# A change to a kernel

A Trainium2 kernel in raw Bass. Each change is traced through the code before it is run; then its result is given, and at the end why.

## The inputs

The reference program's inputs, by name, type and shape:

~~~text
x: float32 [8, 128, 256]
ctx_2048: float32 [8, 128, 256]
mask_BxSxS2_ff0: float32 [8, 128, 128]
mask_BxS2_bk0: bool [8, 128]
g_xattn: float32 [4]
g_ffn: float32 [4]
L0_xattn_ssm_kernel: float32 [16, 256]
L0_xattn_D: float32 [16]
L0_ffn_router_w: float32 [32, 256]
L0_ffn_e_bias: float32 [32]
L0_ffn_W_gate: float32 [32, 256, 128]
L0_ffn_W_up: float32 [32, 256, 128]
L0_ffn_W_down: float32 [32, 128, 256]
L0_ffn_shared_gate: float32 [256, 256]
L0_ffn_shared_up: float32 [256, 256]
L0_ffn_shared_down: float32 [256, 256]
L1_xattn_Wq: float32 [256, 256]
L1_xattn_bq: float32 [256]
L1_xattn_Wkv: float32 [256, 512]
L1_xattn_bkv: float32 [512]
L1_xattn_Wp: float32 [256, 256]
L1_xattn_bp: float32 [256]
L1_ffn_router_w: float32 [16, 256]
L1_ffn_router_bias: float32 [16]
L1_ffn_Wu: float32 [16, 256, 128]
L1_ffn_Wg: float32 [16, 256, 128]
L1_ffn_Wd: float32 [16, 128, 256]
L1_ffn_Su: float32 [1, 256, 256]
L1_ffn_Sg: float32 [1, 256, 256]
L1_ffn_Sd: float32 [1, 256, 256]
L2_xattn_Wq: float32 [256, 256]
L2_xattn_bq: float32 [256]
L2_xattn_Wk: float32 [256, 256]
L2_xattn_bk: float32 [256]
L2_xattn_Wv: float32 [256, 256]
L2_xattn_bv: float32 [256]
L2_ffn_gate_w: float32 [1024, 256]
L2_ffn_gate_b: float32 [1024]
L2_ffn_val_w: float32 [1024, 256]
L2_ffn_val_b: float32 [1024]
L2_ffn_out_w: float32 [256, 1024]
L2_ffn_out_b: float32 [256]
L3_ffn_Wg: float32 [256, 8]
L3_ffn_w1: float32 [8, 256, 1024]
L3_ffn_w2: float32 [8, 1024, 256]
~~~

## The kernel

This version passes the check below. Parts that the changes do not touch are left out, as marked.

~~~python
from contextlib import ExitStack
import concourse.bass as bass
from concourse import mybir
P = 128
NT = 8
T = P * NT
D = 256
DC = D // P
LN_EPS = 1e-5
MAGIC = 12582912.0
F32 = mybir.dt.float32
BF16 = mybir.dt.bfloat16
F16 = mybir.dt.float16
# ... lines 14 to 17 left out
AX = mybir.AxisListType
ARENA = 25 * 1024
class Chain:
    def __init__(self, eng, sem):
        self.eng, self.sem, self.n = eng, sem, 0
# ... lines 23 to 25 left out
    def wait(self):
        self.eng.wait_ge(self.sem, self.n)
    def step(self, ins):
        self.mark(ins)
        self.wait()
def build(nc, A, out):
    ctx = ExitStack()
    sems = {}
    def sem(name):
        if name not in sems:
            sems[name] = ctx.enter_context(nc.semaphore(name))
        return sems[name]
    def sb(name, shape, dt=F32):
        return ctx.enter_context(nc.sbuf_tensor(name, shape, dt))
    with ctx:
        psum = ctx.enter_context(nc.psum_tensor("psum", [P, 8 * 512], F32))
        bank = [psum[:, i * 512:(i + 1) * 512] for i in range(8)]
        x = sb("x", [P, NT, D])
        xn = sb("xn", [P, NT, D])
        xnT = sb("xnT", [P, DC, T])
        ctok = sb("ctok", [P, NT, D])
# ... lines 47 to 52 stand in the diff
        tg = sb("tg", [P, 8])
        stats = sb("stats", [P, NT, 6])
        mv = sb("mv", [P, NT, 2])
# ... lines 56 to 59 left out
        arena = sb("arena", [P, ARENA])
        wring = sb("wring", [P, 10 * 1024])
        class Region:
            def __init__(self, buf, size):
                self.buf, self.at, self.size = buf, 0, size
            def f32(self, *shape):
                n = 1
                for s in shape:
                    n *= s
                v = self.buf[:, self.at:self.at + n]
                self.at += n
                assert self.at <= self.size, self.at
                return shaped(v, shape)
            def bf16(self, *shape):
                n = 1
                for s in shape:
                    n *= s
                words = (n + 1) // 2
                v = self.buf[:, self.at:self.at + words].bitcast(BF16)
# ... lines 79 to 84 stand in the diff
            names = "abcd"[:len(shape)]
            return v.rearrange(f"p ({' '.join(names)}) -> p {' '.join(names)}",
                               **{m: s for m, s in zip(names[1:], shape[1:])})
# ... lines 88 to 103 left out
        def ln_vector(dve, seq, k):
# ... lines 105 to 109 left out
            nc.vector.tensor_scalar(var_eps[:], mv[:, :, 1], LN_EPS, None, ALU.add).then_inc(sem("var_ready"), 1)
# ... lines 111 to 115 left out
            for t in range(NT):
                nc.vector.tensor_scalar(xn[:, t, :], x[:, t, :], mv[:, t, 0:1], rstd[:, t:t + 1],
                                        ALU.subtract, ALU.mult).then_inc(sem("xn_ready"), 1)
# ... lines 119 to 127 left out
        def evacuate_T(act, dst, blocks, ready, k):
            for half in range(2):
                for c in range(DC):
                    act.wait_ge(blocks, 4 * k + 2 * half + c + 1)
                    nc.scalar.copy(dst[:, c, half * 512:(half + 1) * 512], bank[2 * half + c][:]).then_inc(ready, 1)
# ... lines 133 to 152 left out
        z = r.f32(DC, T)
        kpad = sb("kpad", [H0, P + L])
        dcol = sb("dcol", [H0, 1])
        kpad_dram = nc.dram_tensor("kpad_dram", [H0, P + L], F32)
        def l0x_sync(sp):
# ... lines 158 to 165 stand in the diff
            act.dma_start(gates[:, 0:4], A["g_xattn"].rearrange("(o n) -> o n", o=1).to_broadcast([P, 4])).then_inc(sem("gates_loaded"), 16)
            act.dma_start(gates[:, 4:8], A["g_ffn"].rearrange("(o n) -> o n", o=1).to_broadcast([P, 4])).then_inc(sem("gates_loaded"), 16)
            act.wait_ge(sem("gates_loaded"), 32)
            nc.scalar.activation(tg[:], gates[:], ACT.Tanh).then_inc(sem("tg_ready"), 1)
            evacuate_T(act, cT, sem("cT_blocks"), sem("cT_ready"), 0)
            def copy_cTr():
                for half in range(2):
                    for c in range(DC):
                        act.wait_ge(sem("cTr_blocks"), 2 * half + c + 1)
                        nc.scalar.copy(cTr[:, c, half * 512:(half + 1) * 512], bank[4 + 2 * half + c]).then_inc(sem("cTr_ready"), 1)
            ln_scalar(act, 0, copy_cTr)
        def l0x_gpsimd(pool):
# ... lines 178 to 180 left out
            nc.gpsimd.memset(kpad[:, :], 0.0).then_inc(sem("pool_consts"), 1)
            nc.gpsimd.memset(flip, 0.0).then_inc(sem("pool_consts"), 1)
            pool.wait_ge(sem("pool_consts"), 5)
            nc.gpsimd.affine_select(out=ident[:], in_=ident[:], compare_op=ALU.not_equal, fill=1.0, base=0,
                                    pattern=[[-1, P]], channel_multiplier=1).then_inc(sem("ident_ready"), 1)
            nc.gpsimd.affine_select(out=identb[:], in_=identb[:], compare_op=ALU.not_equal, fill=1.0, base=0,
                                    pattern=[[-1, P]], channel_multiplier=1).then_inc(sem("ident_ready"), 1)
            nc.gpsimd.affine_select(out=flip, in_=flip, compare_op=ALU.not_equal, fill=1.0, base=-(P - 1),
                                    pattern=[[1, P]], channel_multiplier=1).then_inc(sem("ident_ready"), 1)
            pool.dma_start(kpad[:, P:P + L], A["ssm"]).then_inc(sem("ssm_loaded"), 16)
            pool.dma_start(dcol[:], A["ssm_d"]).then_inc(sem("ssm_loaded"), 16)
            pool.wait_ge(sem("ssm_loaded"), 32)
            nc.gpsimd.tensor_tensor(kpad[:, P:P + 1], kpad[:, P:P + 1], dcol[:], ALU.add).then_inc(sem("kpad_ready"), 2)
# ... lines 194 to 202 left out
        def l0x_tensor(pe):
# ... lines 204 to 207 left out
            for half in range(2):
                for c in range(DC):
                    nc.tensor.matmul(bank[4 + 2 * half + c], flip, cT[:, c, half * 512:(half + 1) * 512], start=True,
# ... lines 211 to 217 stand in the diff
                pe.wait_ge(sem("kv_ready"), DC * (h + 1))
                if h >= 2:
# ... lines 220 to 230 left out
        def l0x_vector(dve, seq):
            ln_vector(dve, seq, 0)
            dve.wait_ge(sem("xnT_ready"), 4)
            for h in range(H0):
# ... lines 235 to 244 left out
                nc.vector.tensor_reduce(
                    z.rearrange("p c (b s) -> p (c b) s", b=NT)[:, :, h * HD0:(h + 1) * HD0],
                    prod[:, s].rearrange("p c (b j i) -> p (c b) j i", b=NT, j=HD0),
                    AX.X, ALU.add).then_inc(sem("z_ready"), 1)
# ... lines 249 to 292 left out
            def sem(self, what):
                return sem(f"moe_{what}")
            def wait(self, eng, what, n):
                eng.wait_ge(self.sem(what), n + self.before.get(what, 0))
# ... lines 297 to 302 left out
                sp.wait_ge(sem("small_consts"), 1)
# ... lines 304 to 313 left out
                pe.wait_ge(sem("small_consts"), 2)
# ... lines 315 to 408 left out
        class Dense:
# ... lines 410 to 413 left out
            def sem(self, what):
                return sem(f"dense_{what}")
            def wait(self, eng, what, n):
                per_chunk = 4 if what in ("down_done", "x_added") else 2
                eng.wait_ge(self.sem(what), n + per_chunk * self.earlier)
# ... lines 419 to 442 left out
                        last.then_inc(self.sem("down_done"), 1)
# ... lines 444 to 457 left out
            def vector(self, dve, seq):
                def up(m):
                    for half in range(2):
                        u = 2 * m + half
                        self.wait(dve, "silu_done", u + 1)
                        if m >= 2:
                            self.wait(dve, "down_done", 4 * (m - 2) + 2 * half + 2)
                        nc.vector.tensor_tensor(self.hid[:, m % 2, half * 512:(half + 1) * 512], self.scratch[:, half, :],
                                                bank[2 * half + 1][:], ALU.mult).then_inc(self.sem("h_ready"), 1)
                def down(m):
                    for v in range(4 * m, 4 * m + 4):
# ... lines 469 to 472 left out
                        self.wait(dve, "down_done", v + 1)
                        if v >= 4:
                            self.wait(dve, "x_added", v - 3)
                        if self.scale is None:
                            nc.vector.scalar_tensor_tensor(x[:, t:t + 2, :].rearrange("p a d -> p (a d)"), bank[4 + v % 4][:],
                                                           tg[:, self.gate:self.gate + 1],
                                                           x[:, t:t + 2, :].rearrange("p a d -> p (a d)"),
                                                           ALU.mult, ALU.add).then_inc(self.sem("x_added"), 1)
# ... lines 481 to 499 left out
        bp2 = sb("bp2", [P, D])
        bv4 = sb("bv4", [P, D])
        before = sb("before", [P, P], BF16)
        rw0 = sb("rw0", [P, DC, 32])
        ebias = sb("ebias", [P, 32])
        SH0 = sb("sh0", [P, 2, 768])
        E0, K0, C0, NG0, TOPG = 32, 4, 40, 8, 3
# ... lines 507 to 521 left out
        sh_hid = r.f32(2, T)
# ... lines 523 to 526 left out
        exp_hT = r.f32(2, C0)
        y0 = r.f32(E0, D)
# ... lines 529 to 540 stand in the diff
        def l0f_sync2(sp):
            moe0.load_rows_sync(sp)
            with sp.Fori(1, E0 // RING0) as it:
                for s in range(RING0):
                    sp.wait_ge(sem("w0_used"), (it - 1) * RING0 + s + 1)
                    sp.dma_start(w0[:, s, :], A["l0_experts"][bass.ds(it * RING0 + s, 1)].rearrange("o p n -> p (o n)"))\
                      .then_inc(sem(f"ring_loaded{s}"), 16)
        def l0f_gpsimd(pool):
            nc.gpsimd.memset(zeros[:], 0.0).then_inc(sem("small_consts"), 1)
# ... lines 550 to 559 stand in the diff
            moe0.scatter_gpsimd(pool)
            moe0.gather_gpsimd(pool)
# ... lines 562 to 568 stand in the diff
                                            start=(c == 0), stop=(c == DC - 1))
            last.then_inc(sem("router0_done"), 1)
# ... lines 571 to 575 left out
            with pe.Fori(0, E0 // RING0) as it:
                def up(s):
                    e = it * RING0 + s
                    pe.wait_ge(sem(f"ring_loaded{s}"), (it + 1) * 16)
# ... lines 580 to 587 left out
                def turn(s):
                    e = it * RING0 + s
                    pe.wait_ge(sem("h0_ready"), e + 1)
                    if s >= 2:
                        pe.wait_ge(sem("hT0_ready"), e - 1)
                    nc.tensor.transpose(bank[4 + s % 2][:, 0:P], exp_h[:, s % 2, :], ident[:]).then_inc(sem("h0_turned"), 1)
# ... lines 594 to 607 left out
                pe.wait_ge(sem("y0_ready"), it * RING0 + RING0)
        def l0f_scalar(act):
            ln_scalar(act, 1)
            act.wait_ge(sem("router0_done"), 1)
            nc.scalar.activation(scores0.rearrange("p t e -> p (t e)"), bank[4][:, 0:NT * E0], ACT.Sigmoid).then_inc(sem("scores0_ready"), 1)
# ... lines 613 to 615 left out
            with act.Fori(0, E0 // RING0) as it:
                for s in range(RING0 + 2):
# ... lines 618 to 623 left out
                    if s >= 2:
                        act.wait_ge(sem("w0_used"), e - 1)
                        nc.scalar.copy(y0[0:C0, bass.ds(e - 2, 1), :].rearrange("p o d -> p (o d)"), bank[2 + s % 2][0:C0, 0:D])\
                          .then_inc(sem("y0_ready"), 1)
                act.wait_ge(sem("y0_ready"), it * RING0 + RING0)
                act.dma_start(moe0.y_dram[bass.ds(it * RING0 * C0, RING0 * C0), :].rearrange("(e c) d -> c e d", c=C0),
                              y0[0:C0, bass.ds(it * RING0, RING0), :]).then_inc(moe0.sem("y_stored"), 16)
# ... lines 631 to 637 stand in the diff
            m = biased.rearrange("p t (g m) -> p (t g) m", m=GE)
            hi1, lo1, hi2, lo2, top, mid, low, second = gtmp
# ... lines 640 to 643 left out
            seq.mark(nc.vector.tensor_tensor(top, hi1, hi2, ALU.max))
# ... lines 645 to 665 left out
            with dve.Fori(0, E0 // RING0) as it:
                def slots(s):
                    nc.vector.tensor_copy(exp_x[:, s % 4], moe0.rowsT[:, :, bass.ds((it * RING0 + s) * C0, C0)]).then_inc(sem("exp_x_ready"), 1)
# ... lines 669 to 695 left out
        H2, HD2 = 16, 16
        ROWS = 64
# ... lines 698 to 702 left out
        bv2 = sb("bv2", [P, DC])
        sv2 = sb("sv2", [P, DC])
# ... lines 705 to 711 stand in the diff
        zs2 = r.f32(H2, NT)
        rz2 = r.f32(H2, NT)
        nmax2 = r.f32(H2 * NT)
        bias2 = r.f32(H2 * NT)
        qz2_words = arena[:, r.at:r.at + H2 // 2 * T].rearrange("p (a n) -> p a n", a=2)
        qz2 = r.bf16(2, H2 // 2, T)
        rv = Region(wring, 10 * 1024)
        rv.at = RING0 * 768
# ... lines 720 to 724 left out
        rv = Region(wring, RING0 * 768)
        kf2 = rv.f32(NT, D)
        ka2 = rv.bf16(NT, H2, ROWS)
        overlay = r.at
        qf2 = r.f32(NT, D)
# ... lines 730 to 759 stand in the diff
                             (bqk2[:, 0, :], A["l1_bq"].rearrange("(o n) -> o n", o=1).to_broadcast([P, D])),
                             (bqk2[:, 1, :], A["l1_bkv"][0:D].rearrange("(o n) -> o n", o=1).to_broadcast([P, D])),
                             (bv2[:], A["l1_bv"]),
                             (bp2[0:1, :], A["l1_bp"].rearrange("(o n) -> o n", o=1))):
# ... lines 764 to 786 stand in the diff
                eng.wait_ge(sem("qT2_ready"), n + 1 - H2 // 2)
        def l1x_values_tensor(pe):
# ... lines 789 to 796 left out
        def l1x_tensor(pe):
# ... lines 798 to 804 left out
            def turn_pairs(src, numbers):
                for n in numbers:
# ... lines 807 to 811 left out
                    last.then_inc(sem("qkT2_blocks"), 1)
# ... lines 813 to 825 left out
                    last.then_inc(sem("v2_blocks"), 1)
            pe.wait_ge(sem("pads2_ready"), 1)
# ... lines 828 to 870 stand in the diff
                ps = bank[4 + t // 2][:, t % 2 * D:(t % 2 + 1) * D]
                nc.tensor.matmul(ps, first_row[:], bp2[:], start=True, stop=False)
                for c in range(DC):
                    last = nc.tensor.matmul(ps, oT2[:, c, t * P:(t + 1) * P], wp2[:, c, :], start=False, stop=(c == DC - 1))
                if t % 2:
                    last.then_inc(sem("proj2_done"), 1)
        def l1x_values_scalar(act):
            act.wait_ge(sem("l1x_loaded"), L1X_LOADS)
            for f in range(DC):
                for half in range(2):
                    act.wait_ge(sem("v2_done"), 2 * f + half + 1)
                    nc.scalar.activation(vT2[:, f, half * 512:(half + 1) * 512], bank[2 * f + half], ACT.Identity,
                                         bias=bv2[:, f:f + 1]).then_inc(sem("vf2_ready"), 1)
        def l1x_scalar(act):
            kd = kf2.rearrange("p t (h d) -> p (t h) d", h=H2)
            ka = ka2.rearrange("p t h r -> p (t h) r")
            for i in range(2):
                act.wait_ge(sem("kd2_ready"), i + 1)
                nc.scalar.copy(ka[:, :, i * HD2:(i + 1) * HD2], kd).then_inc(sem("ka2_high"), 1)
            def copy_pairs(numbers):
                for n in numbers:
                    act.wait_ge(sem("qkT2_blocks"), n + 1)
                    if n < H2 // 2:
                        nc.scalar.copy(kT2[:, n, :], bf(4 + n % 4)).then_inc(sem("qkT2_ready"), 1)
                    else:
                        nc.scalar.copy(qz2[0:ROWS, 0, n % 8, :], bf(4 + n % 4)[0:ROWS]).then_inc(sem("qkT2_ready"), 1)
            ln_scalar(act, 2, lambda: copy_pairs(range(4)))
            copy_pairs(range(4, H2 // 2))
            for b in range(2):
                act.wait_ge(sem("v2_blocks"), b + 1)
                nc.scalar.copy(v2[:, 4 * b:4 * b + 4, :].rearrange("p t d -> p (t d)"), bf(b)).then_inc(sem("v2_ready"), 1)
            copy_pairs(range(H2 // 2, H2))
            def exp(n):
# ... lines 904 to 923 stand in the diff
                    nc.scalar.activation(oT2[:, c, half * 512:(half + 1) * 512], bank[2 * half + c], ACT.Copy,
                                         scale=sv2[:, c:c + 1]).then_inc(sem("oT2_ready"), 1)
        def l1x_values_vector(dve, seq):
            dve.wait_ge(sem("vf2_ready"), 4)
            seq.step(nc.vector.tensor_reduce(sv2[:], vT2, AX.X, ALU.max, apply_absolute_value=True))
# ... lines 929 to 933 left out
            nc.vector.tensor_scalar(vi2, vT2, MAGIC, None, ALU.subtract).then_inc(sem("vi2_ready"), 1)
        def take2(dve, seq, j, dst, first, n, banks=4):
# ... lines 936 to 940 left out
            nc.vector.engine_nop().then_inc(sem("qkf2_ready"), banks)
# ... lines 942 to 976 left out
        def l1x_vector(dve, seq):
            ln_vector(dve, seq, 2)
            for half in range(2):
# ... lines 980 to 985 left out
                nc.vector.tensor_copy(qa2[:, four, :, 0:3 * HD2].rearrange("p t h (a d) -> p (t h) a d", a=3),
                                      bcast(qf.rearrange("p t (h d) -> p (t h) d", h=H2), 2, 3)).then_inc(sem("qa2_ready"), 1)
            for n in range(H2):
                if n >= H2 // 2:
                    dve.wait_ge(sem("qkT2_blocks"), n + 1)
                    nc.vector.tensor_copy(qz2[ROWS:P, 1, n % 8, :], bf(4 + n % 4)[ROWS:P]).then_inc(sem("qT2_ready"), 1)
# ... lines 992 to 1023 stand in the diff
                    seq.wait()
                    tile_stats(seq, (2 * b - 2, 2 * b - 1))
                dve.wait_ge(sem("proj2_done"), b + 1)
                seq.mark(nc.vector.scalar_tensor_tensor(x[:, 2 * b:2 * b + 2, :].rearrange("p a d -> p (a d)"), bank[4 + b],
                                                        tg[:, 1:2], x[:, 2 * b:2 * b + 2, :].rearrange("p a d -> p (a d)"),
                                                        ALU.mult, ALU.add))
            seq.wait()
            tile_stats(seq, (NT - 2, NT - 1))
        def small_softmax_vector(dve, seq, n, E, ps, shifted, probs, mx, total):
# ... lines 1033 to 1035 left out
            nc.vector.tensor_tensor(shifted, lg, bcast(mx, 2, E), ALU.subtract).then_inc(sem("router_shifted"), 1)
# ... lines 1037 to 1040 left out
        def small_softmax_scalar(act, n, shifted, probs):
            act.wait_ge(sem("router_shifted"), n)
            nc.scalar.activation(probs, shifted, ACT.Exp).then_inc(sem("router_exp"), 1)
# ... lines 1044 to 1049 left out
        E3, N3 = 16, 18
        rw3 = sb("rw3", [P, DC, E3])
        rbias3 = sb("rbias3", [P, E3])
# ... lines 1053 to 1063 left out
        W3 = 10 * 1024 // 768
        w3_at = [(RING0 + s) % W3 for s in range(W3)]
        def w3(m):
            a = w3_at[m % W3] * 768
            return wring[:, a:a + 768]
        def loaded3(pe, m):
            slot = w3_at[m % W3]
            pe.wait_ge(sem(f"ring_loaded{slot}"), 16 * (m // W3 + 1 + (E0 // RING0 if slot < RING0 else 0)))
        def scale3(m, t):
# ... lines 1073 to 1092 stand in the diff
        def l1f_scalar(act):
            ln_scalar(act, 3)
            small_softmax_scalar(act, 1, shifted3, probs3)
            dense3.scalar(act)
# ... lines 1097 to 1103 stand in the diff
                                             bcast(rbias3[:], 1, NT), ALU.add))
            top_mask(seq, val3, top3, rep3, E3, 2, mix3)
            seq.step(nc.vector.tensor_tensor(mix3, mix3, probs3, ALU.mult))
# ... lines 1107 to 1113 stand in the diff
        wx4 = SH0[:].rearrange("p m n -> p (m n)").rearrange("p (j c n) -> p j c n", j=3, c=DC)
        bqk4 = sb("bqk4", [P, 2, DC])
        HID = 4 * D
        r = Region(arena, ARENA)
        r.at = 19 * 1024
# ... lines 1119 to 1141 left out
        class Attention:
            def __init__(self, name, gate, q, k, v, earlier):
                self.name, self.gate, self.q, self.k, self.v, self.earlier = name, gate, q, k, v, earlier
            def sem(self, what):
                return sem(f"attn_{what}")
            def wait(self, eng, what, n):
                per_run = NT if what in ("p_ready", "out_done") else 2
                eng.wait_ge(self.sem(what), n + per_run * self.earlier)
# ... lines 1150 to 1165 left out
            def scalar(self, act):
# ... lines 1167 to 1170 left out
                for i in range(2):
                    self.wait(act, "p_blocks", i + 1)
                    nc.scalar.copy(pT4[:, 4 * i:4 * i + 4, :].rearrange("p b q -> p (b q)"), bank[6 + i]).then_inc(self.sem("pT_ready"), 1)
# ... lines 1174 to 1233 left out
        def l2x_scalar(act):
            ln_scalar(act, 4)
            act.wait_ge(sem("l2x_loaded"), L2X_LOADS)
            for j, dst in enumerate((qT4, kT4)):
                for f in range(DC):
                    for half in range(2):
                        act.wait_ge(sem("qk4_done"), 4 * j + 2 * f + half + 1)
                        nc.scalar.activation(dst[:, f, half * 512:(half + 1) * 512], bank[4 * j + 2 * f + half], ACT.Identity,
                                             bias=bqk4[:, j, f:f + 1]).then_inc(sem("qk4_ready"), 1)
# ... lines 1243 to 1258 left out
        r.at = 14 * 1024
# ... lines 1260 to 1271 left out
        r.at = 10 * 1024
# ... lines 1273 to 1282 left out
        def l2f_bias_sync(sp):
            for j in range(2):
                sp.dma_start(bias5[:, j, :], A[("l2_gate_b", "l2_val_b")[j]].rearrange("(p n) -> p n", p=P)).then_inc(sem("l2f_bias_loaded"), 16)
        def l2f_sync(sp):
# ... lines 1287 to 1289 left out
            sp.dma_start(bout5, A["l2_out_b"].rearrange("(o n) -> o n", o=1).to_broadcast([P, D])).then_inc(sem("l2f_bias_loaded"), 16)
# ... lines 1291 to 1307 left out
        def l2f_sync2(sp):
            assert w3_at[(N3 - 1) % W3] * 768 >= 3 * NW and all(w3_at[m % W3] * 768 >= 3 * NW for m in range(W3, N3))
            dense3.wait(sp, "down_done", 4 * W3)
            for j, name in enumerate(("l2_gate_w", "l2_val_w", "l2_out_w")):
                sp.dma_start(w5[:, j, :].rearrange("p (c n) -> p c n", n=HID if j < 2 else D),
                             A[name].rearrange("(c p) n -> p c n", p=P)).then_inc(sem(f"w5_loaded{j}"), 16)
        def wabs_scalar(act):
            for j in range(3):
                act.wait_ge(sem(f"w5_loaded{j}"), 16)
                if j:
                    act.wait_ge(sem("wabs_done"), j)
# ... lines 1319 to 1325 stand in the diff
            dve.wait_ge(sem("gam5_ready"), 1)
            for j in range(3):
                seq.mark(nc.vector.tensor_scalar(w5[:, j, :], w5[:, j, :], igam5[:, j:j + 1], 1.0, ALU.mult, ALU.min))
            seq.wait()
            for j in range(3):
                seq.mark(nc.vector.tensor_scalar(w5[:, j, :], w5[:, j, :], -1.0, MAGIC, ALU.max, ALU.add))
            seq.wait()
            for j in range(3):
                nc.vector.tensor_scalar(w5q[:, j, :], w5[:, j, :], MAGIC, None, ALU.subtract).then_inc(sem("w5q_ready"), 1)
        def l2f_tensor(pe):
# ... lines 1336 to 1361 left out
            def turn(t):
                pe.wait_ge(sem("hq5_ready"), t + 1)
                if t >= 2:
                    pe.wait_ge(sem("hqT5_ready"), t - 1)
                for c in range(HC):
                    last = nc.tensor.transpose(bf(4 + t % 2)[:, c * P:(c + 1) * P], hq5[:, t % 2, c * P:(c + 1) * P], identb[:])
                last.then_inc(sem("hqT5_blocks"), 1)
# ... lines 1369 to 1385 left out
        def l2f_scalar(act):
            ln_scalar(act, 5)
            for n in range(2):
                act.wait_ge(sem("xqT5_blocks"), n + 1)
                nc.scalar.copy(xqT5[:, :, n * 512:(n + 1) * 512], bf(n).rearrange("p (c t) -> p c t", c=DC)).then_inc(sem("xqT5_ready"), 1)
# ... lines 1391 to 1412 left out
        def l2f_vector(dve, seq):
# ... lines 1414 to 1434 left out
            def hidden(t):
# ... lines 1436 to 1447 left out
                nc.vector.tensor_scalar(h5[:, i, :], h5[:, i, :], igh5[:, i:i + 1], MAGIC, ALU.mult, ALU.add).then_inc(sem("h5_shifted"), 1)
# ... lines 1449 to 1469 left out
        def l3x_gpsimd(pool):
# ... lines 1471 to 1473 left out
            nc.gpsimd.tensor_scalar(off6, mask6, -1.0, 1e30, ALU.add, ALU.mult).then_inc(sem("mask6_steps"), 1)
# ... lines 1475 to 1489 left out
        rw7 = sb("rw7", [P, DC, E7])
# ... lines 1491 to 1499 left out
        top7 = r.f32(NT, 8)
        rep7 = r.f32(NT, E7 + 8)
# ... lines 1502 to 1508 stand in the diff
            for i in range(2):
                sp.dma_start(w7[:, i, :], A["l3_experts"][i]).then_inc(sem(f"w7_loaded{i}"), 16)
            moe7.load_rows_sync(sp)
            with sp.Fori(1, E7 // 2) as it:
                for i in range(2):
                    sp.wait_ge(sem("down7_done"), (it - 1) * 6 + 3 * i + 3)
                    sp.dma_start(w7[:, i, :], A["l3_experts"][bass.ds(it * 2 + i, 1)].rearrange("o p n -> p (o n)"))\
                      .then_inc(sem(f"w7_loaded{i}"), 16)
# ... lines 1517 to 1523 stand in the diff
            with pe.Fori(0, E7 // 2) as it:
                for i in range(2):
# ... lines 1526 to 1553 left out
        def l3f_vector(dve, seq):
# ... lines 1555 to 1570 left out
            nc.vector.engine_nop().then_inc(sem("x_final"), 1)
            moe7.combine_vector(dve, NT * K7 // 2)
            nc.vector.engine_nop().then_inc(sem("x_final"), 1)
# ... lines 1574 to 1590 left out
        def _(sp):
# ... lines 1592 to 1610 left out
        def _(pool):
# ... lines 1612 to 1620 left out
        def _(act):
# ... lines 1622 to 1630 left out
        def _(pe):
# ... lines 1632 to 1640 left out
        def _(dve):
# ... lines 1642 to 1698 left out
~~~

## The check

Each version is built for the chip and then run in the instruction-level simulator with its race detector on. The run must end, and the outputs must be finite and agree with the reference within bounds. A version can fail by a data race, a semaphore race, a deadlock, NaN or inf, wrong values, a read of memory that it has not written, or a refusal by the build. The simulator fills memory that was never written with NaN and refuses most reads of bytes that still belong to an earlier tile.

## Change 1, to the kernel above

~~~diff
--- before.py
+++ after.py
@@ -47,6 +47,7 @@
         cT = sb("cT", [P, DC, T])
         ident = sb("ident", [P, P])
         identb = sb("identb", [P, P], BF16)
+        minus_base = sb("minus_base", [P, P], F16)
         identh = sb("identh", [P, P], F16)
         onesb = sb("onesb", [P, P], BF16)
         gates = sb("gates", [P, 8])
@@ -79,6 +80,9 @@
                 self.at += words
                 assert self.at <= self.size, self.at
                 return shaped(v, shape)
+            def f16(self, *shape):
+                v = self.bf16(*shape)
+                return v.bitcast(F16)
         def shaped(v, shape):
             if len(shape) == 1:
                 return v
@@ -158,8 +162,8 @@
             sp.dma_start(ctok[:], A["ctx"].rearrange("b s d -> s b d")).then_inc(sem("ctx_loaded"), 16)
             sp.dma_start(x[:], A["x"].rearrange("b s d -> s b d")).then_inc(sem("x_loaded"), 16)
             sp.wait_ge(sem("kpad_ready"), 2)
-            sp.dma_start(kpad_dram[:], kpad[:]).then_inc(sem("kpad_stored"), 16)
-            sp.wait_ge(sem("kpad_stored"), 16)
+            sp.dma_start(kpad_dram[:], kpad[:]).then_inc(sem("toep_loaded"), 16)
+            sp.wait_ge(sem("toep_loaded"), 16)
             sp.dma_start(toep, bass.AP(tensor=kpad_dram[:].tensor, offset=1,
                                        ap=[[1, P], [P + L, H0], [1, L]])).then_inc(sem("toep_loaded"), 16)
         def l0x_scalar(act):
@@ -211,7 +215,7 @@
                                      stop=True).then_inc(sem("cTr_blocks"), 1)
             ln_tensor(pe, 0)
             pe.wait_ge(sem("xnT_ready"), 4)
-            pe.wait_ge(sem("toep_loaded"), 16)
+            pe.wait_ge(sem("toep_loaded"), 32)
             pe.wait_ge(sem("cTr_ready"), 4)
             for h in range(H0):
                 s = h % 2
@@ -529,12 +533,12 @@
         RING0 = 8
         w0 = wring[:, 0:RING0 * 768].rearrange("p (s n) -> p s n", s=RING0)
         def dense_small_loaded(pe, m):
-            pe.wait_ge(sem("l0f_small_loaded"), 16 * 3)
+            pe.wait_ge(sem("small_loaded"), 16 * 3)
         shared0 = Dense("shared0", 2, 4, lambda m: SH0[:, m, :], dense_small_loaded, sh_hid, sh_scr)
         def l0f_sync(sp):
-            sp.dma_start(rw0[:], A["l0_router"].rearrange("(c p) e -> p c e", p=P)).then_inc(sem("l0f_small_loaded"), 16)
-            sp.dma_start(ebias[:], A["l0_ebias"].rearrange("(o n) -> o n", o=1).to_broadcast([P, E0])).then_inc(sem("l0f_small_loaded"), 16)
-            sp.dma_start(SH0[:], A["l0_shared"].rearrange("m p n -> p m n")).then_inc(sem("l0f_small_loaded"), 16)
+            sp.dma_start(rw0[:], A["l0_router"].rearrange("(c p) e -> p c e", p=P)).then_inc(sem("small_loaded"), 16)
+            sp.dma_start(ebias[:], A["l0_ebias"].rearrange("(o n) -> o n", o=1).to_broadcast([P, E0])).then_inc(sem("small_loaded"), 16)
+            sp.dma_start(SH0[:], A["l0_shared"].rearrange("m p n -> p m n")).then_inc(sem("small_loaded"), 16)
             moe0.clear_rows(sp)
             for s in range(RING0):
                 sp.dma_start(w0[:, s, :], A["l0_experts"][s]).then_inc(sem(f"ring_loaded{s}"), 16)
@@ -550,10 +554,10 @@
             nc.gpsimd.affine_select(out=before[:], in_=onesb[:], compare_op=ALU.is_ge, fill=0.0, base=-1,
                                     pattern=[[1, P]], channel_multiplier=-1).then_inc(sem("small_consts"), 1)
             moe0.constants(pool)
-            nc.gpsimd.memset(bp2[:], 0.0).then_inc(sem("bias_rows_cleared"), 1)
-            nc.gpsimd.memset(bv4[:], 0.0).then_inc(sem("bias_rows_cleared"), 1)
+            nc.gpsimd.memset(bp2[:], 0.0).then_inc(sem("small_consts"), 1)
+            nc.gpsimd.memset(bv4[:], 0.0).then_inc(sem("small_consts"), 1)
             nc.gpsimd.memset(onesf[:], 1.0).then_inc(sem("small_consts"), 1)
-            pool.wait_ge(sem("small_consts"), 3)
+            pool.wait_ge(sem("small_consts"), 5)
             nc.gpsimd.affine_select(out=first_row[:], in_=onesf[:], compare_op=ALU.is_ge, fill=0.0, base=0,
                                     pattern=[[0, P]], channel_multiplier=-1).then_inc(sem("small_consts"), 1)
         def l0f_gpsimd2(pool):
@@ -562,7 +566,7 @@
         def l0f_tensor(pe):
             ln_tensor(pe, 1)
             pe.wait_ge(sem("xnT_ready"), 8)
-            pe.wait_ge(sem("l0f_small_loaded"), 48)
+            pe.wait_ge(sem("small_loaded"), 16 * 3)
             for t in range(NT):
                 for c in range(DC):
                     last = nc.tensor.matmul(bank[4][:, t * E0:(t + 1) * E0], xnT[:, c, t * P:(t + 1) * P], rw0[:, c, :],
@@ -631,7 +635,7 @@
         def l0f_vector(dve, seq):
             ln_vector(dve, seq, 1)
             dve.wait_ge(sem("scores0_ready"), 1)
-            dve.wait_ge(sem("l0f_small_loaded"), 48)
+            dve.wait_ge(sem("small_loaded"), 16 * 3)
             seq.mark(nc.vector.memset(gval[:, :, NG0:2 * NG0], NONE))
             seq.mark(nc.vector.memset(mval[:, :, E0:E0 + 8], NONE))
             seq.step(nc.vector.tensor_tensor(biased, scores0, bcast(ebias[:], 1, NT), ALU.add))
@@ -705,7 +709,7 @@
         isv2 = sb("isv2", [P, DC])
         r = Region(arena, ARENA)
         kT2 = r.bf16(H2 // 2, T)
-        v2 = r.bf16(NT, D)
+        v2 = r.f16(NT * D).rearrange("p (t d) -> p t d", t=NT)
         am2 = r.f32(NT * H2)
         s2 = r.f32(NT * H2)
         is2 = r.f32(NT * H2)
@@ -730,30 +734,26 @@
         qa2 = r.bf16(NT, H2, ROWS)
         r = Region(arena, ARENA)
         r.at = overlay
-        SLOTS2, ESLOTS2, RSLOTS2 = 3, 4, 4
-        LAG2 = 3
+        SRING2, ESLOTS2, RSLOTS2 = 3, 3, 5
+        LAG2, TURN_LAG2, COPY_LAG2 = 6, 4, 3
         HALF_BASE = 1024.0
-        MAGIC_HALF = MAGIC + 25600.0
-        at = r.at
         e2 = r.f32(ESLOTS2, T)
-        e2_low = arena[:, at:at + ESLOTS2 * T].bitcast(F16).rearrange("p (s n w) -> p s n w", s=ESLOTS2, w=2)
-        rT2 = r.bf16(RSLOTS2, T)
+        r2 = [r.f16(T) for _ in range(RSLOTS2)]
+        rT2 = [r.f16(T) for _ in range(RSLOTS2)]
         o2 = r.f32(NT, D)
-        oT2 = r.f32(DC, T)
+        oT2 = Region(arena, ARENA).f32(DC, T)
         def bf(i):
             return bank[i].bitcast(BF16)
-        def hf(i):
-            return bank[i].bitcast(F16)
-        def moved_by_vector(n):
-            return n % 2 == 1
-        def moved_before(n, by_vector):
-            return sum(moved_by_vector(m) == by_vector for m in range(n))
-        def moved(eng, n):
-            eng.wait_ge(sem("rT2_by_vector"), moved_before(n + 1, True))
-            eng.wait_ge(sem("rT2_by_scalar"), moved_before(n + 1, False))
+        def turned_by_tensor(n):
+            return n % 4 == 3
+        def tensor_turns(n):
+            return sum(turned_by_tensor(m) for m in range(n))
+        def scores_at(n):
+            a = 2 * (n % SRING2)
+            return psum[:, a * 512:a * 512 + T]
         GH2 = 512 // (NT * HD2)
         def l1x_sync(sp):
-            sp.wait_ge(sem("bias_rows_cleared"), 2)
+            sp.wait_ge(sem("small_consts"), 4)
             for dst, src in ((wq2[:], A["l1_wq"].rearrange("(c p) n -> p c n", p=P)),
                              (wkv2[:], A["l1_wkv"].rearrange("(c p) n -> p c n", p=P)),
                              (wp2[:], A["l1_wp"].rearrange("(c p) n -> p c n", p=P)),
@@ -764,23 +764,40 @@
                 sp.dma_start(dst, src).then_inc(sem("l1x_loaded"), 16)
         L1X_LOADS = 16 * 7
         def l1x_gpsimd(pool):
-            nc.gpsimd.memset(identh[:], 0.0).then_inc(sem("identh_ready"), 1)
-            pool.wait_ge(sem("identh_ready"), 1)
+            nc.gpsimd.memset(minus_base[:], -HALF_BASE).then_inc(sem("small_consts"), 1)
+            nc.gpsimd.memset(identh[:], 0.0).then_inc(sem("small_consts"), 1)
+            pool.wait_ge(sem("small_consts"), 8)
             nc.gpsimd.affine_select(out=identh[:], in_=identh[:], compare_op=ALU.not_equal, fill=1.0, base=0,
-                                    pattern=[[-1, P]], channel_multiplier=1).then_inc(sem("identh_ready"), 1)
+                                    pattern=[[-1, P]], channel_multiplier=1).then_inc(sem("small_consts"), 1)
             moe0.wait(pool, "added", NT * K0)
             nc.gpsimd.memset(qa2.rearrange("p t h r -> p (t h) r")[:, :, 3 * HD2:ROWS], 0.0).then_inc(sem("pads2_ready"), 1)
             pool.wait_ge(sem("pads2_ready"), 1)
-            nc.gpsimd.memset(qz2_words[ROWS:P, 0], 0.0).then_inc(sem("qz2_cleared"), 1)
-            nc.gpsimd.memset(qz2_words[0:ROWS, 1], 0.0).then_inc(sem("qz2_cleared"), 1)
-            pool.wait_ge(sem("qz2_cleared"), 2)
+            nc.gpsimd.memset(qz2_words[ROWS:P, 0], 0.0).then_inc(sem("pads2_ready"), 1)
+            nc.gpsimd.memset(qz2_words[0:ROWS, 1], 0.0).then_inc(sem("pads2_ready"), 1)
+            pool.wait_ge(sem("pads2_ready"), 3)
         def l1x_rounds_gpsimd(pool):
             for n in range(H2 * NT):
                 pool.wait_ge(sem("e2_ready"), n + 1)
                 if n:
                     pool.wait_ge(sem("r2_ready"), n)
-                slot = e2[:, n % ESLOTS2, :]
-                nc.gpsimd.tensor_scalar(slot, slot, 1.0, MAGIC_HALF, ALU.mult, ALU.add).then_inc(sem("r2_ready"), 1)
+                if n >= RSLOTS2:
+                    if turned_by_tensor(n - RSLOTS2):
+                        pool.wait_ge(sem("rT2_blocks"), tensor_turns(n - RSLOTS2 + 1))
+                    else:
+                        turned2(pool, n - RSLOTS2)
+                nc.gpsimd.tensor_scalar(r2[n % RSLOTS2], e2[:, n % ESLOTS2, :], 1.0, HALF_BASE, ALU.mult, ALU.add).then_inc(sem("r2_ready"), 1)
+        def turned2(eng, n):
+            if turned_by_tensor(n):
+                eng.wait_ge(sem("rT2_by_scalar"), tensor_turns(n + 1))
+            else:
+                by_dma = sum(not turned_by_tensor(m) for m in range(n % RSLOTS2, n + 1, RSLOTS2))
+                eng.wait_ge(sem(f"rT2_ready{n % RSLOTS2}"), 16 * by_dma)
+        def l1x_turn_sync(sp, n):
+            sp.wait_ge(sem("r2_ready"), n + 1)
+            if n >= RSLOTS2:
+                sp.wait_ge(sem("values2_done"), n - RSLOTS2 + 1)
+            sp.dma_start_transpose(rT2[n % RSLOTS2].rearrange("p (j q) -> p j q", j=NT), r2[n % RSLOTS2])\
+              .then_inc(sem(f"rT2_ready{n % RSLOTS2}"), 16)
         def pair_copied(eng, n):
             eng.wait_ge(sem("qkT2_ready"), n + 1)
             if n >= H2 // 2:
@@ -828,43 +845,46 @@
             pe.wait_ge(sem("qa2_ready"), 2)
             turn_pairs(qa2, range(H2 // 2, H2))
             pe.wait_ge(sem("v2_ready"), 2)
-            pe.wait_ge(sem("qz2_cleared"), 2)
+            pe.wait_ge(sem("pads2_ready"), 3)
             pair_copied(pe, H2 - 1)
             def scores(n):
                 h, t = n // NT, n % NT
-                if n >= 2:
-                    pe.wait_ge(sem("e2_ready"), n - 1)
+                if n >= SRING2:
+                    pe.wait_ge(sem("e2_ready"), n - SRING2 + 1)
                 for half in range(2):
-                    last = nc.tensor.matmul(bank[2 * (n % 2) + half], qz2[:, h % 2, h // 2, t * P:(t + 1) * P],
+                    last = nc.tensor.matmul(bank[2 * (n % SRING2) + half], qz2[:, h % 2, h // 2, t * P:(t + 1) * P],
                                             kT2[:, h // 2, half * 512:(half + 1) * 512], start=True, stop=True)
                 last.then_inc(sem("scores2_done"), 1)
             def turn(n):
                 pe.wait_ge(sem("r2_ready"), n + 1)
-                if n >= SLOTS2:
-                    moved(pe, n - SLOTS2)
+                if tensor_turns(n):
+                    pe.wait_ge(sem("rT2_by_scalar"), tensor_turns(n))
                 for j in range(NT):
-                    last = nc.tensor.transpose(hf(4 + n % SLOTS2)[:, j * P:(j + 1) * P], e2_low[:, n % ESLOTS2, j * P:(j + 1) * P, 0], identh[:])
+                    last = nc.tensor.transpose(bank[7].bitcast(F16)[:, j * P:(j + 1) * P], r2[n % RSLOTS2][:, j * P:(j + 1) * P], identh[:])
                 last.then_inc(sem("rT2_blocks"), 1)
             def values(n):
                 h, t = n // NT, n % NT
-                moved(pe, n)
-                if t == 0 and h % GH2 == 0 and h:
-                    pe.wait_ge(sem("o2_ready"), h // GH2)
+                g = h // GH2
+                turned2(pe, n)
+                if t == 0 and h % GH2 == 0 and g:
+                    pe.wait_ge(sem("o2_ready"), g)
+                dst = bank[6][:, (h % GH2 * NT + t) * HD2:(h % GH2 * NT + t + 1) * HD2]
                 for j in range(NT):
-                    last = nc.tensor.matmul(bank[7][:, (h % GH2 * NT + t) * HD2:(h % GH2 * NT + t + 1) * HD2], rT2[:, n % RSLOTS2, j * P:(j + 1) * P],
-                                            v2[:, j, h * HD2:(h + 1) * HD2], start=(j == 0), stop=(j == NT - 1))
+                    of_block = v2[:, j, h * HD2:(h + 1) * HD2]
+                    nc.tensor.matmul(dst, rT2[n % RSLOTS2][:, j * P:(j + 1) * P], of_block, start=(j == 0), stop=False)
+                    last = nc.tensor.matmul(dst, minus_base[:], of_block, start=False, stop=(j == NT - 1))
                 last.then_inc(sem("values2_done"), 1)
             U = H2 * NT
-            pe.wait_ge(sem("identh_ready"), 2)
-            for n in range(U + LAG2 + 2):
+            pe.wait_ge(sem("small_consts"), 9)
+            for n in range(U + LAG2):
                 if n < U:
                     scores(n)
-                if LAG2 <= n < U + LAG2:
-                    turn(n - LAG2)
-                if n >= LAG2 + 2:
-                    values(n - LAG2 - 2)
+                if TURN_LAG2 <= n < U + TURN_LAG2 and turned_by_tensor(n - TURN_LAG2):
+                    turn(n - TURN_LAG2)
+                if n >= LAG2:
+                    values(n - LAG2)
             pe.wait_ge(sem("o2_ready"), H2 // GH2)
-            pe.wait_ge(sem("small_consts"), 4)
+            pe.wait_ge(sem("small_consts"), 6)
             transpose_T(pe, o2, sem("oT2_blocks"))
             pe.wait_ge(sem("oT2_ready"), 4)
             for t in range(NT):
@@ -904,20 +924,20 @@
                 h, t = n // NT, n % NT
                 act.wait_ge(sem("bias2_ready"), n + 1)
                 if n >= ESLOTS2:
-                    act.wait_ge(sem("rT2_blocks"), n - ESLOTS2 + 1)
-                nc.scalar.activation(e2[:, n % ESLOTS2, :], psum[:, n % 2 * T:(n % 2 + 1) * T], ACT.Exp, bias=bias2[:, n:n + 1],
+                    act.wait_ge(sem("r2_ready"), n - ESLOTS2 + 1)
+                nc.scalar.activation(e2[:, n % ESLOTS2, :], scores_at(n), ACT.Exp, bias=bias2[:, n:n + 1],
                                      scale=s2[:, t * H2 + h:t * H2 + h + 1], accum_out=zs2[:, h, t:t + 1]).then_inc(sem("e2_ready"), 1)
             def copy_T(n):
-                act.wait_ge(sem("rT2_blocks"), n + 1)
+                act.wait_ge(sem("rT2_blocks"), tensor_turns(n + 1))
                 if n >= RSLOTS2:
                     act.wait_ge(sem("values2_done"), n - RSLOTS2 + 1)
-                nc.scalar.activation(rT2[:, n % RSLOTS2, :], hf(4 + n % SLOTS2), ACT.Copy, bias=-HALF_BASE).then_inc(sem("rT2_by_scalar"), 1)
+                nc.scalar.copy(rT2[n % RSLOTS2], bank[7].bitcast(F16)).then_inc(sem("rT2_by_scalar"), 1)
             U = H2 * NT
-            for n in range(U + LAG2):
+            for n in range(U + COPY_LAG2):
                 if n < U:
                     exp(n)
-                if n >= LAG2 and not moved_by_vector(n - LAG2):
-                    copy_T(n - LAG2)
+                if n >= COPY_LAG2 and turned_by_tensor(n - COPY_LAG2):
+                    copy_T(n - COPY_LAG2)
             for half in range(2):
                 for c in range(DC):
                     act.wait_ge(sem("oT2_blocks"), 2 * half + c + 1)
@@ -992,32 +1012,25 @@
             def top(n):
                 h, t = n // NT, n % NT
                 dve.wait_ge(sem("scores2_done"), n + 1)
-                seq.step(nc.vector.tensor_reduce(nmax2[:, n:n + 1], psum[:, n % 2 * T:(n % 2 + 1) * T], AX.X, ALU.max, negate=True))
+                seq.step(nc.vector.tensor_reduce(nmax2[:, n:n + 1], scores_at(n), AX.X, ALU.max, negate=True))
                 nc.vector.tensor_scalar(bias2[:, n:n + 1], nmax2[:, n:n + 1], s2[:, t * H2 + h:t * H2 + h + 1], LN255,
                                         ALU.mult, ALU.add).then_inc(sem("bias2_ready"), 1)
-            def move_T(n):
-                dve.wait_ge(sem("rT2_blocks"), n + 1)
-                if n >= RSLOTS2:
-                    dve.wait_ge(sem("values2_done"), n - RSLOTS2 + 1)
-                nc.vector.tensor_scalar(rT2[:, n % RSLOTS2, :], hf(4 + n % SLOTS2), HALF_BASE, None, ALU.subtract).then_inc(sem("rT2_by_vector"), 1)
             def scale_out(g):
+                dve.wait_ge(sem("e2_ready"), GH2 * NT * (g + 1))
                 seq.step(nc.vector.reciprocal(rz2[:, g * GH2:(g + 1) * GH2, :], zs2[:, g * GH2:(g + 1) * GH2, :]))
                 dve.wait_ge(sem("values2_done"), GH2 * NT * (g + 1))
                 nc.vector.tensor_tensor(
                     o2.rearrange("p t (h d) -> p h t d", d=HD2)[:, g * GH2:(g + 1) * GH2],
-                    bank[7].rearrange("p (h t d) -> p h t d", h=GH2, t=NT),
+                    bank[6].rearrange("p (h t d) -> p h t d", h=GH2, t=NT),
                     bcast(rz2[:, g * GH2:(g + 1) * GH2, :], 3, HD2), ALU.mult).then_inc(sem("o2_ready"), 1)
             pair_copied(dve, H2 - 1)
             dve.wait_ge(sem("vi2_ready"), 1)
             U = H2 * NT
-            for n in range(U + LAG2 + 1):
-                past = n - LAG2 - 2
-                if 0 < past < U and past % (GH2 * NT) == 0:
+            for n in range(U):
+                past = n - LAG2 - 3
+                if past > 0 and past % (GH2 * NT) == 0:
                     scale_out(past // (GH2 * NT) - 1)
-                if n < U:
-                    top(n)
-                if LAG2 + 1 <= n and moved_by_vector(n - LAG2 - 1):
-                    move_T(n - LAG2 - 1)
+                top(n)
             scale_out(H2 // GH2 - 1)
             for b in range(4):
                 if b:
@@ -1073,20 +1086,26 @@
             return mix3[:, t, m:m + 1] if m < E3 else tg[:, 5:6]
         dense3 = Dense("dense3", N3, 5, w3, loaded3, hid3, scr3, scale=scale3, earlier=2, ends=True)
         def l1f_sync(sp):
-            sp.dma_start(rw3[:], A["l1_router"].rearrange("(c p) e -> p c e", p=P)).then_inc(sem("l1f_small_loaded"), 16)
-            sp.dma_start(rbias3[:], A["l1_rbias"].rearrange("(o n) -> o n", o=1).to_broadcast([P, E3])).then_inc(sem("l1f_small_loaded"), 16)
+            sp.wait_ge(sem("small_loaded"), 16 * 3)
+            sp.dma_start(rw3[:], A["l1_router"].rearrange("(c p) e -> p c e", p=P)).then_inc(sem("small_loaded"), 16)
+            sp.dma_start(rbias3[:], A["l1_rbias"].rearrange("(o n) -> o n", o=1).to_broadcast([P, E3])).then_inc(sem("small_loaded"), 16)
+        def l1f_weights_sync(sp, m):
+            sp.dma_start(w3(m), A["l1_experts"][m]).then_inc(sem(f"ring_loaded{w3_at[m % W3]}"), 16)
         def l1f_sync2(sp):
             sp.wait_ge(sem("v2_blocks"), 2)
-            for m in range(N3):
-                if m == W3 - RING0:
-                    sp.wait_ge(sem("qkT2_blocks"), H2 // 2)
-                if m >= W3:
-                    dense3.wait(sp, "down_done", 4 * (m - W3) + 4)
-                sp.dma_start(w3(m), A["l1_experts"][m]).then_inc(sem(f"ring_loaded{w3_at[m % W3]}"), 16)
+            sp.wait_ge(sem("qkT2_blocks"), H2 // 2)
+            for n in range(H2 * NT):
+                if not turned_by_tensor(n):
+                    l1x_turn_sync(sp, n)
+                if n % 8 == 7 and n // 8 < W3:
+                    l1f_weights_sync(sp, n // 8)
+            for m in range(W3, N3):
+                dense3.wait(sp, "down_done", 4 * (m - W3) + 4)
+                l1f_weights_sync(sp, m)
         def l1f_tensor(pe):
             ln_tensor(pe, 3)
             pe.wait_ge(sem("xnT_ready"), 16)
-            pe.wait_ge(sem("l1f_small_loaded"), 32)
+            pe.wait_ge(sem("small_loaded"), 16 * 5)
             router_tensor(pe, E3, rw3, bank[6])
             dense3.tensor(pe)
             wsum_tensor(pe)
@@ -1097,7 +1116,7 @@
             wabs_scalar(act)
         def l1f_vector(dve, seq):
             ln_vector(dve, seq, 3)
-            dve.wait_ge(sem("l1f_small_loaded"), 32)
+            dve.wait_ge(sem("small_loaded"), 16 * 5)
             small_softmax_vector(dve, seq, 1, E3, bank[6], shifted3, probs3, mx3, total3)
             seq.mark(nc.vector.memset(val3[:, :, E3:E3 + 8], NONE))
             seq.step(nc.vector.tensor_tensor(val3[:, :, 0:E3], bank[6][:, 0:NT * E3].rearrange("p (t e) -> p t e", t=NT),
@@ -1107,7 +1126,6 @@
             seq.step(nc.vector.tensor_reduce(total3, mix3, AX.X, ALU.add))
             seq.step(nc.vector.reciprocal(total3, total3))
             seq.step(nc.vector.scalar_tensor_tensor(mix3, mix3, tg[:, 5:6], bcast(total3, 2, E3), ALU.mult, ALU.mult))
-            nc.vector.engine_nop().then_inc(sem("mix3_ready"), 1)
             bias5_vector(dve, seq)
             dense3.vector(dve, seq)
             gam_vector(dve, seq)
@@ -1319,7 +1337,7 @@
                 nc.scalar.activation(wjunk5, w5[:, j, :], ACT.Abs, accum_out=wabs5[:, j:j + 1]).then_inc(sem("wabs_done"), 1)
         def wsum_tensor(pe):
             pe.wait_ge(sem("wabs_done"), 3)
-            pe.wait_ge(sem("small_consts"), 4)
+            pe.wait_ge(sem("small_consts"), 6)
             dense3.wait(pe, "h_ready", 2 * N3)
             nc.tensor.matmul(bank[0][:, 0:3], onesf[:], wabs5[:], start=True, stop=True).then_inc(sem("wsum_done"), 1)
         def ternary_vector(dve, seq):
@@ -1502,7 +1520,8 @@
         h7 = r.f32(2, FC7, C7)
         y7 = r.f32(2, 3, D)
         def l3f_sync(sp):
-            sp.dma_start(rw7[:], A["l3_router"].rearrange("(c p) e -> p c e", p=P)).then_inc(sem("rw7_loaded"), 16)
+            sp.wait_ge(sem("small_loaded"), 16 * 5)
+            sp.dma_start(rw7[:], A["l3_router"].rearrange("(c p) e -> p c e", p=P)).then_inc(sem("small_loaded"), 16)
             moe7.clear_rows(sp)
         def l3f_sync2(sp):
             sp.wait_ge(sem("down5_done"), NT)
@@ -1517,7 +1536,7 @@
         def l3f_tensor(pe):
             ln_tensor(pe, 7)
             pe.wait_ge(sem("xnT_ready"), 28)
-            pe.wait_ge(sem("rw7_loaded"), 16)
+            pe.wait_ge(sem("small_loaded"), 16 * 6)
             router_tensor(pe, E7, rw7, bank[4])
             moe7.positions_tensor(pe, bank[5])
             moe7.rows_tensor(pe)
~~~

### Trace

1. Diff in order.
- `minus_base` [P,P] F16 added to SBUF; `Region.f16` added as a bitcast of `bf16`.
- `kpad_stored` folded into `toep_loaded` (16, then 32).
- `l0f_small_loaded`, `l1f_small_loaded`, `rw7_loaded` folded into `small_loaded` (48, 80, 96).
- `bias_rows_cleared`, `identh_ready` folded into `small_consts`; `qz2_cleared` into `pads2_ready`.
- `v2` becomes F16; score ring of 3 (banks 0-5), `e2` of 3, `r2` and `rT2` of 5, `oT2` at arena word 0; lags 6, 4, 3.
- Pool writes `r2`; SP transposes three of four rounds by DMA; PE turns the fourth into bank 7 and ACT copies it.
- Values go to bank 6 with a `minus_base` matmul.
- DVE loses `move_T`; `scale_out` gets a new trigger. `mix3_ready` is dropped.
- `l1f_sync2` interleaves turns with weight loads.

2. `toep_loaded`: one DMA brings it to 16, SP waits 16 before issuing the second, and PE waits 32. No second DMA is in flight at the first wait, so 16 means the store landed. Closed by `sp.wait_ge(sem("toep_loaded"), 16)`.

3. `small_loaded`: three loads give 48. Can a later load fill a wait for 48? `l1f_sync` begins with `sp.wait_ge(sem("small_loaded"), 16 * 3)`, so its two loads start after 48 and end at 80. `l3f_sync` waits 80 before the load that ends at 96. Each wait names a full sum.

4. `small_consts`: zeros 1, before 2, bp2 3, bv4 4, onesf 5, first_row 6, minus_base 7, identh memset 8, identh select 9. Waits: 4 for both bias rows, 5 before first_row, 6 for first_row, 8 before the select, 9 before the rounds. All increments are on the Pool queue, whose FIFO order the Trainium skill's PSUM page states as strict. `pads2_ready` 1, then 3, matches its waits. The counts agree.

5. Space from `overlay`: old words were e2 4096 + rT2 2048 + o2 2048 + oT2 2048 = 10240. New words are e2 3072 + r2 2560 + rT2 2560 + o2 2048 = 10240. No growth. `oT2` covers words 0 to 2047, where `kT2` lay. It is written after `oT2_blocks`, which PE raises after every scores matmul, so the old reads are over.

6. Ring reuse. `exp(n)` waits `r2_ready` n-2, so Pool has consumed round n-3 from that `e2` slot. Pool at n>=5 waits on the reader of n-5: n=8 reuses round 3's slot and waits `rT2_blocks` 1; n=5 waits `rT2_ready0` at 16. SP's turn of n=5 waits `values2_done` 1, and `copy_T(7)` waits `values2_done` 3, which covers round 2 in slot 2. The per-slot semaphore never has two DMAs in flight, since Pool's write of n follows the transpose of n-5 when that was a DMA. Orders hold.

7. Is the DMA transpose legal? It is issued from SP, 2-byte, 128 partitions, SBUF destination. The Trainium skill's DMA page allows this on HWDGE, and only one stream transposes. The block layout of `"p (j q) -> p j q"` for the builder call is not shown; nothing printed contradicts it.

8. PE against ACT, middle trip with round 7 (7 % 4 == 3). ACT iteration 10 does `exp(10)` then `copy_T(7)`, waiting `rT2_blocks` 2. PE raises it at iteration 11, after `scores(11)`, which waits `e2_ready` 9, already given by `exp(8)`. `values(4)` at PE iteration 10 waits on a DMA of round 4, not on ACT. No cycle there.

9. PE against DVE at a group boundary. GH2 = 512 // (8*16) = 4, so a group is 32 rounds. PE runs `values(n - LAG2)` with LAG2 = 6. At PE iteration 38 it first issues `scores(38)`, then calls `values(32)`: h = 4, t = 0, g = 1, so `if t == 0 and h % GH2 == 0 and g:` holds and PE waits `o2_ready` >= 1.

10. Who raises `o2_ready` to 1? Among printed lines only `scale_out(0)`. The DVE loop has `past = n - LAG2 - 3` = n - 9, and calls it when past is 32, so at n = 41, before `top(41)`. Ahead of it on the DVE queue are `top(0)` to `top(40)`.

11. Can DVE reach n = 41 while PE stands at iteration 38? `top(38)` waits `scores2_done` 39, which `scores(38)` gives. `top(39)` waits `scores2_done` 40, which needs `scores(39)` at PE iteration 39. That comes behind the `o2_ready` wait on the same PE queue. Waits block their own queue, so `scores(39)` is never issued.

12. Does another order escape? The matmuls sit in program order behind the wait, and DVE's instructions sit in order behind `top(39)`'s wait. Before the change, LAG2 = 3 and past = n - 5 put `scale_out(0)` at DVE n = 37, ahead of `top(37)`, while PE's wait came at iteration 37 through `values(n - LAG2 - 2)`. Those met; the new numbers miss by three rounds. To meet PE's iteration 38, `scale_out(0)` would have to precede `top(39)`. The cycle is PE waits `o2_ready`, DVE waits `scores2_done` 40, PE.

13. Remaining places. Pool, ACT and SP wind down behind this: ACT stops at `exp(39)` for `bias2_ready` 40. Bank 6 itself is guarded by that same `o2_ready` wait. `r2` holds 1024 plus a rounded weight up to about 255; F16 spacing there is 1, so integers stay exact, and `minus_base` removes 1024 times each value row. The readers of `mix3_ready`, if any, lie in omitted lines.

14. Weighing: semaphore merges, slots, space and arithmetic close on printed lines. The group-boundary cycle is certain on every schedule, at round 32 of the second layer's attention, long before any output is stored. The forecast is a hang, with PE waiting for `o2_ready` 1 and DVE for `scores2_done` 40.

Verdict before the run: it deadlocks (chance of passing: 3 in 100).

### Result

The version deadlocked.

~~~text
DeadlockException: Deadlock detected!
simulate(): machine quiescent with 45 timeline(s) still parked — deadlock:
  core 0 I-1019: parked on SemWait { wait: SyncWait { sync_type: semaphore, id: 168, ant_name: Some("e2_ready"), wait_mode: sem_ge_imm, wait_value: Some(40), wait_reg: None }, receive_overhead_ns: 8 }
  core 0 I-1934: parked on SemWait { wait: SyncWait { sync_type: semaphore, id: 169, ant_name: Some("rT2_blocks"), wait_mode: sem_ge_imm, wait_value: Some(9), wait_reg: None }, receive_overhead_ns: 4 }
  core 0 I-267: parked on SemWait { wait: SyncWait { sync_type: semaphore, id: 129, ant_name: Some("values2_done"), wait_mode: sem_ge_imm, wait_value: Some(33), wait_reg: None }, receive_overhead_ns: 0 }
  core 0 I-4035: parked on SemWait { wait: SyncWait { sync_type: semaphore, id: 242, ant_name: Some("o2_ready"), wait_mode: sem_ge_imm, wait_value: Some(1), wait_reg: None }, receive_overhead_ns: 29 }
~~~

## Trying a fix

Steps 9 to 12 found it. I-4035 parks on `o2_ready` 1 in `values(32)`; `e2_ready` 40, `rT2_blocks` 9 and `values2_done` 33 match Pool round 39, `copy_T(35)` and SP's turn of 37 behind it. The printed list is cut. `scale_out(0)` must precede `top(39)`.

~~~diff
--- before.py
+++ after.py
@@ -1028,5 +1028,5 @@
             U = H2 * NT
             for n in range(U):
-                past = n - LAG2 - 3
+                past = n - LAG2 - 1
                 if past > 0 and past % (GH2 * NT) == 0:
                     scale_out(past // (GH2 * NT) - 1)
~~~

`scale_out(0)` now runs at n = 39, after `top(38)`, which `scores(38)` feeds. Its own waits, `e2_ready` 32 and `values2_done` 32, need PE only through iteration 37, so `o2_ready` reaches 1 and PE goes on. Rounds 64 and 96 repeat this at n = 71 and 103. No count or space changes. What remains is a fault hidden behind the hang, such as the layout of the DMA transpose or an unprinted reader of `mix3_ready`; neither looks likely. Chance of passing: 86 in 100.

The patched version passed the check.

The run confirms that the cycle at the group boundary was the fault and that no second one stood behind it in the simulator; the patched version was not run on a chip. The patch cures the fault: it moves one call earlier on the DVE queue, adds no wait and keeps every other part of the change.

## Why change 1 failed

The rule comes from the code: a wait blocks all later work on its own queue, so the call that satisfies it must not stand behind a wait for work queued after it. Before the change, `scale_out(0)` came at n = 37, ahead of `top(37)`, and PE's wait came in its iteration 37, after `scores(37)`. A chip would be harmed too (not run): the Trainium skill's hang-debugging page names unsatisfiable semaphore waits as a cause of hangs.

The trace in hindsight. The forecast was right, by the true cause; steps 9 to 11 decided it.

Step 12 is false in "the new numbers miss by three rounds": `scale_out(0)` may come as late as n = 39, before `top(39)`, and came at 41, so they miss by two, as the repair's change from 3 to 1 shows.

Step 13 is false in "ACT stops at `exp(39)` for `bias2_ready` 40": ACT's iteration 38 ends with `copy_T(35)`, which waits for a turn that PE issues only in iteration 39.

The doubts on the transpose layout in step 7 and on `mix3_ready` in step 13 rested on unseen code; the patched version passed, which settles them for the simulator only.

To carry over. When a change alters the lag between two engines' software-pipelined loops, recompute on both sides the iteration of every group-boundary wait and of the call that satisfies it, and check that nothing ahead of that call waits for work queued behind the wait.
